# A change to a kernel

A Trainium2 kernel in raw Bass for eight cores. Each change is traced through the code before it is run; then its result is given, and at the end why.

## The inputs

From the reference program:

~~~python
kernel_name = 'mk_seq_preln_d1_jaxref_2048_3bf881'
def setup_inputs(seed: int = 0):
    np.random.seed(seed)
    _w = jnp.asarray
    def _L0_attn_setup():
        import jax, jax.numpy as jnp
        import numpy as np
        HIDDEN = 2048
        NUM_HEADS = 16
        HEAD_DIM = HIDDEN // NUM_HEADS
        RANK = 64
        BATCH = 1
        SEQ = 2048
        key = jax.random.key(seed)
        k1, k2, k3, k4, k5 = jax.random.split(key, 5)
        s_in = 0.02
        return {'hidden_states': jax.random.normal(k1, (BATCH, SEQ, HIDDEN), jnp.float32), 'Wq': jax.random.normal(k2, (RANK, HIDDEN), jnp.float32) * s_in, 'Wk': jax.random.normal(k3, (RANK, HIDDEN), jnp.float32) * s_in, 'Wv': jax.random.normal(k4, (HIDDEN, HIDDEN), jnp.float32) * s_in, 'Wo': jax.random.normal(k5, (HIDDEN, HIDDEN), jnp.float32) * s_in}
    _L0_attn_in = _L0_attn_setup()
    def _L0_ffn_setup():
        import jax, jax.numpy as jnp
        import numpy as np
        B, S, D, H = (4, 2048, 2048, 8192)
        def fwht(x):
            orig_shape = x.shape
            n = orig_shape[-1]
            x = x.reshape(-1, n)
            h = 1
            while h < n:
                xb = x.reshape(-1, n // (2 * h), 2, h)
                a = xb[:, :, 0, :]
                b = xb[:, :, 1, :]
                x = jnp.stack([a + b, a - b], axis=2).reshape(-1, n)
                h *= 2
            scale = jnp.asarray(1.0 / np.sqrt(n), dtype=x.dtype)
            return (x * scale).reshape(orig_shape)
        key = jax.random.key(seed)
        kx, k1, k2, k3 = jax.random.split(key, 4)
        x = jax.random.normal(kx, (B, S, D), dtype=jnp.float32)
        W1 = jax.random.normal(k1, (H, D), dtype=jnp.float32) * (1.0 / np.sqrt(D))
        W2 = jax.random.normal(k2, (D, H), dtype=jnp.float32) * (1.0 / np.sqrt(H))
        W3 = jax.random.normal(k3, (H, D), dtype=jnp.float32) * (1.0 / np.sqrt(D))
        return {'x': x, 'W1': W1, 'W2': W2, 'W3': W3}
    _L0_ffn_in = _L0_ffn_setup()
    _d = {
        "L0_attn_hidden_states": _L0_attn_in["hidden_states"],
        "L0_attn_Wq": _L0_attn_in["Wq"],
        "L0_attn_Wk": _L0_attn_in["Wk"],
        "L0_attn_Wv": _L0_attn_in["Wv"],
        "L0_attn_Wo": _L0_attn_in["Wo"],
        "L0_ffn_W1": _L0_ffn_in["W1"],
        "L0_ffn_W2": _L0_ffn_in["W2"],
        "L0_ffn_W3": _L0_ffn_in["W3"],
    }
    _x0 = _d["L0_attn_hidden_states"]
    _d["L0_attn_hidden_states"] = jax.random.normal(jax.random.fold_in(jax.random.key(seed), 1), (2, 4096, 2048), dtype=_x0.dtype)
    del _x0
    return _d
~~~

## The kernel

This version passes the check below. Parts that the changes do not touch are left out, as marked.

~~~python
import numpy as np
import ml_dtypes
import concourse.bass as bass
import concourse.mybir as mybir
from concourse.bass_utils import run_bass_kernel_spmd
from contextlib import ExitStack
F32 = mybir.dt.float32
BF16 = mybir.dt.bfloat16
U8 = mybir.dt.uint8
AF = mybir.ActivationFunctionType
ALU = mybir.AluOpType
AX = mybir.AxisListType.X
D = 2048
S = 4096
HD = 8192
NJ = S // 128
NG = NJ // 4
OWN = 1024
NI = OWN // 128
NA = HD // 128
EPS = 1e-5
FWHT_SCALE = 1.0 / float(np.sqrt(HD))
KB = 1024
TAIL = NA - 4
UNITS = ([(a + da, tt) for a in range(0, TAIL, 2) for tt in range(2) for da in range(2)]
         + [(a, tt) for tt in range(2) for a in range(TAIL, NA)])
UNIT_OF = {at: u for u, at in enumerate(UNITS)}
def build_program():
    nc = bass.Bass("TRN2", target_bir_lowering=False)
    xT = nc.dram_tensor("xT", [NJ, 128, D], F32, kind="ExternalInput").ap()
    wqkH = nc.dram_tensor("wqkH", [128, 16 * 128], F32, kind="ExternalInput").ap()
    wvH = nc.dram_tensor("wvH", [16, 128, 16 * 128], F32, kind="ExternalInput").ap()
    woH = nc.dram_tensor("woH", [4, 128, 4 * D], F32, kind="ExternalInput").ap()
    w1H = nc.dram_tensor("w1H", [NA, 128, 16 * 128], F32, kind="ExternalInput").ap()
    w3H = nc.dram_tensor("w3H", [NA, 128, 16 * 128], F32, kind="ExternalInput").ap()
    w2H = nc.dram_tensor("w2H", [64, 128, 4 * 512], F32, kind="ExternalInput").ap()
    h64p_in = nc.dram_tensor("h64p", [128, 128], BF16, kind="ExternalInput").ap()
    idt_in = nc.dram_tensor("idt", [128, 128], BF16, kind="ExternalInput").ap()
    out = nc.dram_tensor("out", [OWN, D], F32, kind="ExternalOutput").ap()
    x2_dram = nc.dram_tensor("x2_scratch", [OWN, D], F32, kind="Internal").ap()
    es = ExitStack()
    with es:
        def sb(name, shape, dtype):
            return es.enter_context(nc.sbuf_tensor(name, shape, dtype))
        def sem(name):
            return es.enter_context(nc.semaphore(name))
        def sems(name, n):
            return [sem(f"{name}{i}") for i in range(n)]
        idt = sb("idt_t", [128, 128], BF16)
        h64p = sb("h64p_t", [128, 128], BF16)
        onesf = sb("onesf", [128, 1], F32)
        eps_t = sb("eps_t", [128, 1], F32)
        bn = [sb(f"bn{i}", [128, 4, 6], F32) for i in range(2)]
        mv = sb("mv", [128, NJ, 2], F32)
        lnv = sb("lnv", [128, NJ], F32)
        rstd = sb("rstd", [128, NJ], F32)
        mx = sb("mx", [128, 8, NG + 1], F32)
        m_bf = sb("m_bf", [128, 8], BF16)
        linv = sb("linv", [128, 8], F32)
        pacc = sb("pacc", [128, 512], F32)
        lo_f = [pacc[:, :], sb("lo1", [128, 512], F32)[:, :]]
        ar = sb("arena", [128, 202 * KB], U8)
        R0, R1, R2, R3 = 0, 128 * KB, 160 * KB, 192 * KB
        def carve(off, dtype, *shape):
            nb = int(np.prod(shape)) * mybir.dt.size(dtype)
            ap = ar[:, off:off + nb].bitcast(dtype)
            if len(shape) == 2:
                ap = ap.rearrange("p (c t) -> p c t", c=shape[0], t=shape[1])
            if len(shape) == 3:
                ap = ap.rearrange("p (b c t) -> p b c t", b=shape[0], c=shape[1], t=shape[2])
            return ap
        y_tok = carve(R0, BF16, 4, NJ, 512)
        wo_sb = carve(R0, BF16, 16, D)
        u_sb = carve(R0 + 64 * KB, BF16, 16, OWN)
        y2n = [carve(R0 + (96 + 4 * i) * KB, BF16, 16, 128) for i in range(2)]
        xb = [carve(R0 + (104 + 8 * i) * KB, F32, 4, 512) for i in range(3)]
        hp = carve(R0, BF16, 64, OWN)
        pt = carve(R1, BF16, NJ, 512)
        wqk = carve(R1, BF16, 16, 128)
        wqk_f = carve(R1 + 4 * KB, F32, 16, 128)
        avg = carve(R1 + 12 * KB, F32, 128)
        kt = [carve(R1 + 13 * KB + KB * i, BF16, 4, 128) for i in range(2)]
        y2 = carve(R1, BF16, 16, OWN)
        yT = [carve(R2 + 16 * KB * i, BF16, 16, 512) for i in range(2)]
        z_sb = carve(R2, BF16, 16, OWN)
        w1_sb = [carve(R2 + 8 * KB * i, BF16, 16, 128) for i in range(4)]
        w3_sb = [carve(R2 + 8 * KB * i + 4 * KB, BF16, 16, 128) for i in range(4)]
        w2_sb = [carve(R2 + 4 * KB * i if i < 8 else R1 + 4 * KB * (i - 8), BF16, 4, 512)
                 for i in range(16)]
        kf = carve(R3, BF16, S)
        qf = carve(R3 + 8 * KB, BF16, OWN)
        wv_sb = [carve(R3, BF16, 16, 128), carve(R3 + 4 * KB, BF16, 16, 128),
                 carve(R0 + 96 * KB, BF16, 16, 128), carve(R0 + 100 * KB, BF16, 16, 128)]
        wv_early = [carve(R0 + 88 * KB, BF16, 16, 128), carve(R0 + 92 * KB, BF16, 16, 128)]
        sg = [carve(R3 + KB * i, BF16, 512) for i in range(6)]
        h1s = [carve(R3 + 6 * KB + 2 * KB * i, BF16, OWN) for i in range(2)]
        x3 = [carve(R3 + 2 * KB * i, F32, 512) for i in range(4)]
        pair = [es.enter_context(nc.psum_tensor(f"pp{i}", [128, 1024], F32)) for i in range(4)]
        bank = [pair[i // 2][:, (i % 2) * 512:(i % 2 + 1) * 512] for i in range(8)]
        bank_t = [b.bitcast(BF16).rearrange("p (c t) -> p c t", c=8, t=128) for b in bank]
        bank_bf = [b.bitcast(BF16) for b in bank]
        s_cst = sem("s_cst")
        s_idt = sem("s_idt")
        s_wqk = sem("s_wqk")
        s_wm = sem("s_wm")
        s_wc = sem("s_wc")
        s_x = sems("s_xld", NJ)
        s_bn = sem("s_bn")
        s_mv = sem("s_mv")
        s_rs = sem("s_rs")
        s_nmD = sem("s_nmD")
        s_T = sem("s_T")
        s_Te = sem("s_Te")
        s_K = sem("s_K")
        s_ks = sem("s_ks")
        s_kT = sem("s_kT")
        s_kf = sem("s_kf")
        s_S = sem("s_S")
        s_rm = sem("s_rm")
        s_mb = sem("s_mb")
        s_tr = sem("s_tr")
        s_aug = sem("s_aug")
        s_ST = sem("s_ST")
        s_exp = sem("s_exp")
        s_ay = sem("s_ay")
        s_z = sem("s_z")
        s_lred = sem("s_lred")
        s_l = sem("s_l")
        s_linv = sem("s_linv")
        s_wv = sems("s_wv", 4)
        s_v = sem("s_v")
        s_u = sem("s_u")
        s_wo = sems("s_wo", 4)
        s_wom = sem("s_wom")
        s_xb = sems("s_xb", 3)
# ... lines 136 to 139 left out
        s_y2n = sem("s_y2n")
        s_xst = sems("s_xst", 3)
        s_y2t = sem("s_y2t")
        s_w1 = sems("s_w1_", 4)
        s_w3 = sems("s_w3_", 4)
        s_g = sem("s_g")
        s_lm = sem("s_lm")
        s_silu = sem("s_silu")
        s_hid = sem("s_hid")
        s_h = sem("s_h")
        s_h1e = sem("s_h1e")
        s_lo = sem("s_lo")
        s_sc = sem("s_sc")
        s_sct = sems("s_sct", 2)
        s_h64 = sem("s_h64")
        s_h2e = sem("s_h2e")
        s_h2d = sem("s_h2d")
        s_w2 = sems("s_w2_", 16)
        s_w2m = sem("s_w2m")
        s_dn = sem("s_dn")
        s_x2l = sems("s_x2l", 4)
        s_x3 = sem("s_x3")
        s_out = sems("s_out", 4)
        N_CST = 4
        LAST = (NG - 1) * 512
        M1 = NJ + 4
        def wv_buf(i):
            return wv_early[i - 2] if i in (2, 3) else wv_sb[i % 4]
        def burst_base(i):
            return 4 if i < 18 else 0
        def kf_count(g):
            return g + 1 + min(g + 1, 2)
        def pool_program(e):
            def load_x(jc):
                e.dma_start(out=y_tok[:, :, jc, :],
                            in_=xT[jc, :, :].rearrange("p (b t) -> p b t", b=4, t=512)).then_inc(s_x[jc], 16)
            for jc in range(NJ):
                load_x(jc)
            def load_wv(i):
                e.dma_start(out=wv_buf(i).rearrange("p c q -> p (c q)"),
                            in_=wvH[i, :, :]).then_inc(s_wv[i % 4], 16)
            def load_wo(q):
                e.dma_start(out=wo_sb[:, 4 * q:4 * q + 4, :].rearrange("p c o -> p (c o)"),
                            in_=woH[q, :, :]).then_inc(s_wo[q], 16)
            e.wait_ge(s_ST, 32)
            load_wv(0)
            load_wv(1)
            e.wait_ge(s_ay, 20)
            load_wo(0)
            load_wo(1)
            e.wait_ge(s_ay, 24)
            load_wo(2)
            load_wo(3)
            e.wait_ge(s_ay, 28)
            load_wv(2)
            load_wv(3)
            for i in range(4, 16):
                if i == 6:
                    e.wait_ge(s_ay, 32)
                e.wait_ge(s_v, i - 3)
                load_wv(i)
            for a in range(NA):
                if a == 0:
                    e.wait_ge(s_v, 16)
                if a >= 4:
                    e.wait_ge(s_g, UNIT_OF[a - 4, 1] + 1)
                e.dma_start(out=w1_sb[a % 4].rearrange("p c q -> p (c q)"),
                            in_=w1H[a, :, :]).then_inc(s_w1[a % 4], 16)
                if a >= 4:
                    e.wait_ge(s_lm, UNIT_OF[a - 4, 1] + 1)
                e.dma_start(out=w3_sb[a % 4].rearrange("p c q -> p (c q)"),
                            in_=w3H[a, :, :]).then_inc(s_w3[a % 4], 16)
            for q in range(64):
                if q < 8:
                    if q % 2 == 0:
                        e.wait_ge(s_g, UNIT_OF[60 + q // 2, 1] + 1)
                    else:
                        e.wait_ge(s_lm, UNIT_OF[60 + q // 2, 1] + 1)
                elif q < 16:
                    e.wait_ge(s_lm, 128)
                else:
                    ob, bq = divmod(q, 16)
                    e.wait_ge(s_w2m, (2 * ob - 1) * 16 + bq + 1)
                e.dma_start(out=w2_sb[q % 16].rearrange("p c o -> p (c o)"),
                            in_=w2H[q, :, :]).then_inc(s_w2[q % 16], 16)
        def sp_program(e):
            e.dma_start(out=wqk_f.rearrange("p c q -> p (c q)"), in_=wqkH[:, :]).then_inc(s_wqk, 16)
            e.dma_start(out=idt[:, :], in_=idt_in[:, :]).then_inc(s_idt, 16)
            e.dma_start(out=h64p[:, :], in_=h64p_in[:, :]).then_inc(s_idt, 16)
            def load_xb(ic):
                e.dma_start(out=xb[ic % 3].rearrange("p b t -> p (b t)"),
                            in_=xT[ic, :, :]).then_inc(s_xb[ic % 3], 16)
            e.wait_ge(s_ay, 32)
            for ic in range(3):
                load_xb(ic)
            for ic in range(NI):
                e.wait_ge(s_x2, 4 * ic + 4)
                e.dma_start(out=x2_dram[ic * 128:(ic + 1) * 128, :],
                            in_=xb[ic % 3].rearrange("p b t -> p (b t)")).then_inc(s_xst[ic % 3], 16)
                e.wait_ge(s_y2n, ic + 1)
                if ic >= 1:
                    e.wait_ge(s_y2t, 16 * ic)
                e.dma_start_transpose(out=y2[:, :, ic * 128:(ic + 1) * 128],
                                      in_=y2n[ic % 2].rearrange("p c t -> p (c t)")).then_inc(s_y2t, 16)
                if ic + 3 < NI:
                    e.wait_ge(s_xst[ic % 3], 16 * (ic // 3 + 1))
                    load_xb(ic + 3)
            e.wait_ge(s_xst[0], 48)
            e.wait_ge(s_xst[1], 48)
            e.wait_ge(s_xst[2], 32)
            e.wait_ge(s_wom, 32)
            e.wait_ge(s_y2t, 16 * NI)
            for m in range(30):
                e.wait_ge(s_h1e, 4 * m + 4)
                for da in range(2):
                    for s in range(2):
                        row = s * 64 + 2 * m + da
                        e.dma_start(out=hp[row:row + 1, :, :],
                                    in_=h1s[s][da * 64:(da + 1) * 64, :]).then_inc(s_sc, 16)
            for tt in range(2):
                e.wait_ge(s_h1e, 4 * (30 + tt) + 4)
                for j in range(2):
                    for da in range(2):
                        row = TAIL + 2 * j + da
                        e.dma_start(out=hp[row:row + 1, :, tt * 512:(tt + 1) * 512],
                                    in_=h1s[0][da * 64:(da + 1) * 64, j * 512:(j + 1) * 512]
                                    ).then_inc(s_sct[tt], 16)
            e.wait_ge(s_sc, 64 * 30)
            for tt in range(2):
                e.wait_ge(s_sct[tt], 128)
            e.wait_ge(s_h, 256)
            for n in range(32):
                p, tc = divmod(n, 4)
                ob, tg = divmod(p, 2)
                tch = tg * 4 + tc
                if n >= 4:
                    e.wait_ge(s_out[n % 4], 16 * (n // 4))
                e.dma_start(out=x3[n % 4],
                            in_=x2_dram[tch * 128:(tch + 1) * 128,
                                        ob * 512:(ob + 1) * 512]).then_inc(s_x2l[n % 4], 16)
            for k in range(4):
                e.wait_ge(s_out[k], 16 * 8)
        def act_program(e):
            def rs(b):
                two = slice(2 * b, 2 * b + 2)
                e.wait_ge(s_mv, 2 * b + 2)
                e.activation(lnv[:, two], mv[:, two, 1], AF.Ln, bias=eps_t[:, :]).then_inc(s_rs, 1)
                e.wait_ge(s_rs, 2 * b + 1)
                e.activation(rstd[:, two], lnv[:, two], AF.Exp, scale=-0.5).then_inc(s_rs, 1)
            def t_evict(jc):
                g, j4 = divmod(jc, 4)
                if g >= 2 and j4 == 0:
                    e.wait_ge(s_K, 4 * (g - 1))
                for h in range(2):
                    n = 2 * jc + h
                    e.wait_ge(s_T, n + 1)
                    e.copy(yT[g % 2][:, 8 * h:8 * h + 8, j4 * 128:(j4 + 1) * 128],
                           bank_t[n % 4]).then_inc(s_Te, 1)
            def k_scale(jc):
                g, j4 = divmod(jc, 4)
                w = 128 if g < 2 else 64
                e.wait_ge(s_rs, 2 * (jc // 2) + 2)
                e.wait_ge(s_K, 2 * (jc // 2) + 2)
                if g >= 2 and j4 == 0:
                    e.wait_ge(s_kT, g - 1)
                e.activation(kt[g % 2][:, j4, 0:w], bank[4][:, j4 * 128:j4 * 128 + w], AF.Identity,
                             scale=rstd[:, jc:jc + 1]).then_inc(s_ks, 1)
            def kf_evict(g):
                e.wait_ge(s_kT, g + 1)
                cols = slice(g * 512, (g + 1) * 512)
                if g < 2:
                    e.copy(qf[0:64, cols], bank_bf[5][0:64, 0:512]).then_inc(s_kf, 1)
                    e.copy(kf[0:64, cols], bank_bf[5][64:128, 0:512]).then_inc(s_kf, 1)
                else:
                    e.copy(kf[0:64, cols], bank_bf[5][0:64, 0:512]).then_inc(s_kf, 1)
            def kf_evict_pair(h):
                e.wait_ge(s_kT, NG + h)
                e.copy(kf[0:64, LAST + 256 * h:LAST + 256 * (h + 1)],
                       bank_bf[5][0:64, 256 * h:256 * (h + 1)]).then_inc(s_kf, 1)
            e.wait_ge(s_cst, N_CST)
            for slot in range(1, NJ):
                t_evict(slot - 1)
                if slot % 2 == 0:
                    rs((slot - 2) // 2)
                if slot % 2 == 1 and slot >= 3:
                    k_scale(slot - 3)
                    k_scale(slot - 2)
                if slot % 4 == 3 and slot >= 7:
                    kf_evict((slot - 7) // 4)
            t_evict(NJ - 1)
            kf_evict_pair(0)
# ... lines 331 to 334 left out
            for hf in range(2):
                if hf == 1:
                    e.wait_ge(s_ay, 16)
                    e.wait_ge(s_lred, 8)
                for jp in range(16):
                    e.wait_ge(s_ST, 16 * hf + jp + 1)
                    e.activation(pt[:, 2 * jp:2 * jp + 2, :], pair[jp % 2][:, :],
                                 AF.Exp).then_inc(s_exp, 1)
                for dc in range(16):
                    e.wait_ge(s_ay, 16 * hf + dc + 1)
                    b = 4 + dc if dc < 4 else dc % 4
                    e.copy(z_sb[:, dc, hf * 512:(hf + 1) * 512], bank[b]).then_inc(s_z, 1)
            for i in range(16):
                e.wait_ge(s_v, i + 1)
                e.copy(u_sb[:, i, :], pair[i % 4][:, :]).then_inc(s_u, 1)
            def rs2(ic):
                e.wait_ge(s_mv2, ic + 1)
                e.activation(lnv[:, ic:ic + 1], mv[:, ic, 1:2], AF.Ln, bias=eps_t[:, :]).then_inc(s_rs2, 1)
                e.wait_ge(s_rs2, 2 * ic + 1)
                e.activation(rstd[:, ic:ic + 1], lnv[:, ic:ic + 1], AF.Exp, scale=-0.5).then_inc(s_rs2, 1)
            for ic in range(NI):
                rs2(ic)
            def silu(u):
                e.wait_ge(s_g, u + 1)
                if u >= 6:
                    e.wait_ge(s_h, 8 * ((u - 6) // 4 + 1))
                e.activation(sg[u % 6], bank[u % 2], AF.Silu).then_inc(s_silu, 1)
            def scatter_upper(tt):
                e.wait_ge(s_h1e, 4 * (30 + tt) + 4)
                for j in range(2):
                    for da in range(2):
                        row = 64 + TAIL + 2 * j + da
                        e.dma_start(out=hp[row:row + 1, :, tt * 512:(tt + 1) * 512],
                                    in_=h1s[1][da * 64:(da + 1) * 64, j * 512:(j + 1) * 512]
                                    ).then_inc(s_sct[tt], 16)
            def lo_copy(m):
                e.wait_ge(s_h, 8 * m + 8)
                if m >= 1:
                    e.wait_ge(s_h1e, 4 * m)
                for j in range(2):
                    e.copy(lo_f[j], bank[4 + 2 * j]).then_inc(s_lo, 1)
# ... lines 376 to 382 left out
            def h2_evict(i):
                for j in range(2):
                    t = 2 * i + j
                    cols = slice((i // 16) * 512, (i // 16) * 512 + 512)
                    k = t % 32
                    e.wait_ge(s_h64, 4 * t + 4)
                    e.activation(hp[:, 2 * k, cols], bank[burst_base(i) + 2 * j], AF.Copy,
                                 scale=FWHT_SCALE).then_inc(s_h2e, 1)
            for i in range(4):
                h2_evict(i)
            lo_copy(31)
            for i in range(4, 6):
                h2_evict(i)
            scatter_upper(1)
            for i in range(6, 32):
                h2_evict(i)
            for n in range(32):
                p, tc = divmod(n, 4)
                ob, tg = divmod(p, 2)
                tch = tg * 4 + tc
                e.wait_ge(s_x3, n + 1)
                e.dma_start(out=out[tch * 128:(tch + 1) * 128, ob * 512:(ob + 1) * 512],
                            in_=x3[n % 4]).then_inc(s_out[n % 4], 16)
        def dve_program(e):
            e.memset(onesf[:, :], 1.0).then_inc(s_cst, 1)
            e.memset(eps_t[:, :], EPS).then_inc(s_cst, 1)
            e.memset(avg, 1.0 / D).then_inc(s_cst, 1)
            e.memset(kf[64:65, :], 1.0).then_inc(s_cst, 1)
            def center():
                e.wait_ge(s_wm, 1)
                e.tensor_tensor(wqk, wqk_f, bank[7][:, 0:128].unsqueeze(1).broadcast_to([128, 16, 128]),
                                ALU.subtract).then_inc(s_wc, 1)
            def stats(jc):
                e.wait_ge(s_x[jc], 16)
                for b in range(4):
                    e.bn_stats(bn[jc % 2][:, b, :], y_tok[:, b, jc, :]).then_inc(s_bn, 1)
                e.wait_ge(s_bn, 4 * jc + 4)
                e.bn_aggr(mv[:, jc, :], bn[jc % 2][:, :, :]).then_inc(s_mv, 1)
            def norm(jc):
                e.wait_ge(s_rs, 2 * (jc // 2) + 2)
                e.wait_ge(s_T, 2 * jc + 2)
                yv = y_tok[:, :, jc, :]
                e.tensor_scalar(yv, yv, mv[:, jc, 0:1], rstd[:, jc:jc + 1],
                                ALU.subtract, ALU.mult).then_inc(s_nmD, 1)
            def row_max(n, ic, g, b):
                e.wait_ge(s_S, n + 1)
                e.reduce_max(mx[:, ic, g:g + 1], bank[b], axis=AX).then_inc(s_rm, 1)
            def row_max_pair(h):
                for k in range(2):
                    e.wait_ge(s_S, NJ - 4 + 4 * h + 2 * k + 2)
                    e.reduce_max(mx[:, 2 * k:2 * k + 2, NG - 1 + h:NG + h],
                                 bank[2 * h + k].rearrange("p (i t) -> p i t", i=2, t=256),
                                 axis=AX).then_inc(s_rm, 2)
            def max_row(hf, b):
                e.wait_ge(s_rm, M1 + 32 * hf)
                e.reduce_max(m_bf[:, 4 * hf:4 * hf + 4], mx[:, 4 * hf:4 * hf + 4, 0:NG + 1 - hf],
                             axis=AX).then_inc(s_mb, 1)
                e.wait_ge(s_tr, hf + 1)
                e.tensor_scalar_mul(qf[64:65, hf * 512:(hf + 1) * 512], bank_bf[b][0:1, 0:512],
                                    -1.0).then_inc(s_aug, 1)
            def l_reduce(hf, k):
                e.wait_ge(s_exp, 16 * hf + 16)
                if hf == 1:
                    e.wait_ge(s_l, 1)
                e.reduce_sum(pacc[:, 64 * k:64 * k + 64],
                             pt[:, :, 64 * k:64 * k + 64].rearrange("p j i -> p i j"),
                             axis=AX).then_inc(s_lred, 1)
            def l_inverse(hf):
                e.wait_ge(s_l, hf + 1)
                e.reciprocal(linv[:, 4 * hf:4 * hf + 4], bank[4][:, 0:4]).then_inc(s_linv, 1)
            def row_max0(n):
                row_max(n, n % 4, n // 4, 6 + n % 2)
            for slot in range(NJ):
                stats(slot)
                if slot == 1:
                    center()
                if slot >= 8:
                    row_max0(slot - 8)
            row_max0(NJ - 8)
            row_max0(NJ - 7)
            norm(0)
            row_max0(NJ - 6)
            row_max0(NJ - 5)
            norm(1)
            row_max_pair(0)
            row_max_pair(1)
            max_row(0, 4)
            for jc in range(2, NJ):
                norm(jc)
            for k in range(8):
                for m in range(4 * k, 4 * k + 4):
                    row_max(M1 + m, 4 + m // 8, m % 8, 4 + m % 4)
                l_reduce(0, k)
            max_row(1, 5)
            l_inverse(0)
            for k in range(8):
                l_reduce(1, k)
            l_inverse(1)
            def norm2(ic):
                e.wait_ge(s_rs2, 2 * ic + 2)
                if ic >= 2:
                    e.wait_ge(s_y2t, 16 * (ic - 1))
                e.tensor_scalar(y2n[ic % 2].rearrange("p c t -> p (c t)"),
                                xb[ic % 3].rearrange("p b t -> p (b t)"),
                                mv[:, ic, 0:1], rstd[:, ic:ic + 1],
                                ALU.subtract, ALU.mult).then_inc(s_y2n, 1)
            e.wait_ge(s_v, 16)
            for ic in range(NI):
                e.wait_ge(s_xb[ic % 3], 16 * (ic // 3 + 1))
                for ob in range(4):
                    n = 4 * ic + ob
                    xv = xb[ic % 3][:, ob, :]
                    e.wait_ge(s_wom, n + 1)
                    if n == 0:
                        e.wait_ge(s_linv, 2)
# ... lines 498 to 501 left out
                    e.wait_ge(s_x2, n + 1)
                    e.bn_stats(bn[ic % 2][:, ob, :], xv).then_inc(s_bn2, 1)
                e.wait_ge(s_bn2, 4 * ic + 4)
                e.bn_aggr(mv[:, ic, :], bn[ic % 2][:, :, :]).then_inc(s_mv2, 1)
            norm2(NI - 1)
            def combine(m):
                e.wait_ge(s_h, 8 * m + 8)
                if 1 <= m <= 30:
                    e.wait_ge(s_sc, 64 * m)
                if m == 31:
                    e.wait_ge(s_sct[0], 128)
                for j in range(2):
                    cols = slice(j * 512, (j + 1) * 512)
                    bank_b = bank[4 + 2 * j + 1]
                    e.wait_ge(s_lo, 2 * m + j + 1)
                    e.tensor_tensor(h1s[0][:, cols], lo_f[j], bank_b, ALU.add).then_inc(s_h1e, 1)
                    e.tensor_tensor(h1s[1][:, cols], lo_f[j], bank_b, ALU.subtract).then_inc(s_h1e, 1)
# ... lines 519 to 523 left out
                    combine(u // 4)
            def h2_evict(i):
                for j in range(2):
                    t = 2 * i + j
                    cols = slice((i // 16) * 512, (i // 16) * 512 + 512)
                    k = t % 32
                    e.wait_ge(s_h64, 4 * t + 4)
                    e.tensor_scalar_mul(hp[:, 2 * k + 1, cols], bank[burst_base(i) + 2 * j + 1],
                                        FWHT_SCALE).then_inc(s_h2d, 1)
            def residual(n):
                p, tc = divmod(n, 4)
                e.wait_ge(s_dn, n + 1)
                e.wait_ge(s_x2l[n % 4], 16 * (n // 4 + 1))
                e.tensor_tensor(x3[n % 4], x3[n % 4], bank[4 * (p % 2) + tc], ALU.add).then_inc(s_x3, 1)
            for i in range(4):
                h2_evict(i)
            combine(31)
            for i in range(4, 18):
                h2_evict(i)
            for n in range(4):
                residual(n)
            for i in range(18, 32):
                h2_evict(i)
            for n in range(4, 32):
                residual(n)
        def pe_program(e):
            def y_cols(jc, dc):
                return y_tok[:, dc // 4, jc, (dc % 4) * 128:(dc % 4 + 1) * 128]
            def transposes(jc):
                e.wait_ge(s_x[jc], 16)
                for h in range(2):
                    n = 2 * jc + h
                    if n >= 4:
                        e.wait_ge(s_Te, n - 3)
                    for c in range(8):
                        mm = e.transpose(bank_t[n % 4][:, c, :], y_cols(jc, 8 * h + c), idt[:, :])
                    mm.then_inc(s_T, 1)
            def center_mean():
                e.wait_ge(s_wqk, 16)
                e.wait_ge(s_cst, N_CST)
                for c in range(16):
                    mm = e.matmul(bank[7][:, 0:128], avg, wqk_f[:, c, :], start=(c == 0), stop=(c == 15))
                mm.then_inc(s_wm, 1)
            def k_tok(jc):
                g, j4 = divmod(jc, 4)
                w = 128 if g < 2 else 64
                if jc == 0:
                    e.wait_ge(s_wc, 1)
                e.wait_ge(s_Te, 2 * jc + 2)
                if jc >= 2 and jc % 2 == 0:
                    e.wait_ge(s_ks, jc)
                for c in range(16):
                    mm = e.matmul(bank[4][:, j4 * 128:j4 * 128 + w],
                                  yT[g % 2][:, c, j4 * 128:(j4 + 1) * 128], wqk[:, c, 128 - w:128],
                                  start=(c == 0), stop=(c == 15))
                mm.then_inc(s_K, 1)
            def k_transpose(g):
                w = 128 if g < 2 else 64
                e.wait_ge(s_ks, 4 * g + 4)
                if g >= 1:
                    e.wait_ge(s_kf, kf_count(g - 1))
                for j4 in range(4):
                    mm = e.transpose(bank_bf[5][0:w, j4 * 128:(j4 + 1) * 128], kt[g % 2][:, j4, 0:w], idt[:, :])
                mm.then_inc(s_kT, 1)
            def score(n, ii, j, b):
                e.matmul(bank[b], qf[0:64, ii * 128:(ii + 1) * 128], kf[0:64, j * 512:(j + 1) * 512],
                         start=True, stop=True).then_inc(s_S, 1)
            def score0(g, ic):
                n = 4 * g + ic
                if ic == 0:
                    e.wait_ge(s_kf, kf_count(g))
                if n >= 2:
                    e.wait_ge(s_rm, n - 1)
                score(n, ic, g, 6 + n % 2)
            def max_transpose(hf, b):
                e.wait_ge(s_mb, hf + 1)
                for ic in range(4):
                    mm = e.transpose(bank_bf[b][0:1, ic * 128:(ic + 1) * 128],
                                     m_bf[:, 4 * hf + ic:4 * hf + ic + 1], idt[:, :])
                mm.then_inc(s_tr, 1)
            def scores_t(hf, jp):
                if jp >= 2:
                    e.wait_ge(s_exp, 16 * hf + jp - 1)
                for h in range(2):
                    jc = 2 * jp + h
                    mm = e.matmul(bank[2 * (jp % 2) + h], kf[0:65, jc * 128:(jc + 1) * 128],
                                  qf[0:65, hf * 512:(hf + 1) * 512], start=True, stop=True)
                mm.then_inc(s_ST, 1)
            def l_matmul(hf):
                e.wait_ge(s_lred, 8 * hf + 8)
                for ic in range(4):
                    mm = e.matmul(bank[4][:, ic:ic + 1], pacc[:, ic * 128:(ic + 1) * 128], onesf[:, :],
                                  start=True, stop=True)
                mm.then_inc(s_l, 1)
            e.wait_ge(s_idt, 32)
            def k_transpose_pair(h):
                e.wait_ge(s_ks, NJ - 2 + 2 * h)
                e.wait_ge(s_kf, kf_count(NG - 2) + h)
                for j4 in (2 * h, 2 * h + 1):
                    mm = e.transpose(bank_bf[5][0:64, j4 * 128:(j4 + 1) * 128], kt[(NG - 1) % 2][:, j4, 0:64],
                                     idt[:, :])
                mm.then_inc(s_kT, 1)
            def score0_pair(h):
                e.wait_ge(s_kf, kf_count(NG - 2) + 1 + h)
                e.wait_ge(s_Te, 2 * NJ)
                for ic in range(4):
                    e.matmul(bank[2 * h + ic // 2][:, (ic % 2) * 256:(ic % 2 + 1) * 256],
                             qf[0:64, ic * 128:(ic + 1) * 128],
                             kf[0:64, LAST + 256 * h:LAST + 256 * (h + 1)],
                             start=True, stop=True).then_inc(s_S, 1)
            for slot in range(NJ):
                if slot == 1:
                    center_mean()
                if slot >= 2:
                    k_tok(slot - 2)
                if slot % 4 == 2 and slot >= 6:
                    k_transpose((slot - 6) // 4)
                if slot >= 8:
                    score0(*divmod(slot - 8, 4))
                transposes(slot)
            k_tok(NJ - 2)
            k_transpose_pair(0)
            score0(NG - 2, 0)
            score0(NG - 2, 1)
            k_tok(NJ - 1)
            score0(NG - 2, 2)
            score0(NG - 2, 3)
            score0_pair(0)
            k_transpose_pair(1)
            score0_pair(1)
            max_transpose(0, 4)
            for hf in range(2):
                e.wait_ge(s_aug, hf + 1)
                e.wait_ge(s_rm, M1 + 32 * hf)
                if hf == 0:
                    e.wait_ge(s_Te, 64)
                else:
                    e.wait_ge(s_z, 14)
                scores_t(hf, 0)
                if hf == 1:
                    e.wait_ge(s_z, 16)
                    e.wait_ge(s_linv, 1)
                scores_t(hf, 1)
                for jp in range(16):
                    e.wait_ge(s_exp, 16 * hf + jp + 1)
                    for jc in (2 * jp, 2 * jp + 1):
                        if hf == 0:
                            e.wait_ge(s_nmD, jc + 1)
                        for dc in range(4):
                            mm = e.matmul(bank[4 + dc], y_cols(jc, dc), pt[:, jc, :],
                                          start=(jc == 0), stop=(jc == NJ - 1))
                            if jc == NJ - 1:
                                mm.then_inc(s_ay, 1)
                    if jp + 2 < 16:
                        scores_t(hf, jp + 2)
                for dc in range(4, 16):
                    if dc >= 8:
                        e.wait_ge(s_z, 16 * hf + dc - 3)
                    for jc in range(NJ):
                        mm = e.matmul(bank[dc % 4], y_cols(jc, dc), pt[:, jc, :],
                                      start=(jc == 0), stop=(jc == NJ - 1))
                    mm.then_inc(s_ay, 1)
                    if hf == 0 and dc < 12:
                        for m in range(4 * (dc - 4), 4 * (dc - 4) + 4):
                            if m < 4:
                                e.wait_ge(s_z, m + 1)
                            else:
                                e.wait_ge(s_rm, M1 + m - 3)
                            score(M1 + m, 4 + m // 8, m % 8, 4 + m % 4)
                    if hf == 0 and dc == 13:
                        e.wait_ge(s_rm, M1 + 32)
                        max_transpose(1, 5)
                    if dc == 13:
                        e.wait_ge(s_z, 16 * hf + 4)
                        l_matmul(hf)
            for i in range(16):
                e.wait_ge(s_wv[i % 4], 16 * (i // 4 + 1))
                if i == 2:
                    e.wait_ge(s_linv, 2)
                if i >= 4:
                    e.wait_ge(s_u, i - 3)
                for c in range(16):
                    if i == 0:
                        e.wait_ge(s_z, 16 + max(c + 1, 14))
                    if i == 1 and c == 0:
                        e.wait_ge(s_z, 32)
                    for hf in range(2):
                        mm = e.matmul(bank[2 * (i % 4) + hf], wv_buf(i)[:, c, :],
                                      z_sb[:, c, hf * 512:(hf + 1) * 512],
                                      start=(c == 0), stop=(c == 15))
                mm.then_inc(s_v, 1)
            for ic in range(NI):
                for ob in range(4):
                    n = 4 * ic + ob
                    if n >= 6:
                        e.wait_ge(s_x2, n - 5)
                    for c in range(16):
                        if n == 0:
                            if c % 4 == 0:
                                e.wait_ge(s_wo[c // 4], 16)
                            e.wait_ge(s_u, max(c + 1, 13))
                        mm = e.matmul(bank[n % 6], u_sb[:, c, ic * 128:(ic + 1) * 128],
                                      wo_sb[:, c, ob * 512:(ob + 1) * 512],
                                      start=(c == 0), stop=(c == 15))
                    mm.then_inc(s_wom, 1)
            def had(m):
                lo, hi = slice(0, 64), slice(64, 128)
                e.wait_ge(s_hid, 4 * m + 4)
                if m >= 1:
                    e.wait_ge(s_h1e, 4 * m)
                for j in range(2):
                    bank_a, bank_b = bank[4 + 2 * j], bank[4 + 2 * j + 1]
                    x, y = sg[(4 * m + 2 * j) % 6], sg[(4 * m + 2 * j + 1) % 6]
                    e.matmul(bank_a[lo, :], h64p[lo, 0:64], x[lo, :], start=True, stop=True).then_inc(s_h, 1)
                    e.matmul(bank_b[lo, :], h64p[hi, 64:128], x[hi, :], start=True, stop=True).then_inc(s_h, 1)
                    e.matmul(bank_a[hi, :], h64p[lo, 0:64], y[lo, :], start=True, stop=True).then_inc(s_h, 1)
                    e.matmul(bank_b[hi, :], h64p[hi, 64:128], y[hi, :], start=True, stop=True).then_inc(s_h, 1)
            for u in range(128):
                a, tt = UNITS[u]
                e.wait_ge(s_w1[a % 4], 16 * (a // 4 + 1))
                e.wait_ge(s_y2t, 64 * tt + 64)
                if u < 2:
                    e.wait_ge(s_x2, 31 + u)
                else:
                    e.wait_ge(s_silu, u - 1)
                for c in range(16):
                    mm = e.matmul(bank[u % 2], w1_sb[a % 4][:, c, :], y2[:, c, tt * 512:(tt + 1) * 512],
# ... lines 751 to 824 left out
            for i in range(16):
                e.wait_ge(s_h2e, min(2 * (i + 16) + 2, 64) if i else 36)
                e.wait_ge(s_h2d, 2 * (i + 16) + 2 if i else 36)
                for b in range(4 * i, 4 * i + 4):
                    down(1, b)
                if 18 + i < 32:
                    if i == 0:
                        e.wait_ge(s_x3, 4)
                    else:
                        e.wait_ge(s_h2e, 2 * (17 + i) + 2)
                        e.wait_ge(s_h2d, 2 * (17 + i) + 2)
# ... lines 836 to 839 left out
        with nc.Block() as block:
# ... lines 841 to 844 left out
            block.tensor(pe_program)
    return nc
def _hadamard(n):
    h = np.array([[1.0]], dtype=np.float32)
    while h.shape[0] < n:
        h = np.block([[h, h], [h, -h]])
    return h
def _down_rows():
    rows = np.empty((64, 128), dtype=np.int64)
    a = np.arange(64) * 128
    for k in range(32):
        rows[2 * k, 0:64] = a + 2 * k
        rows[2 * k, 64:128] = a + 2 * k + 1
        rows[2 * k + 1, 0:64] = a + 64 + 2 * k + 1
        rows[2 * k + 1, 64:128] = a + 64 + 2 * k
    return rows
def prep_inputs(L0_attn_hidden_states, L0_attn_Wq, L0_attn_Wk, L0_attn_Wv,
                L0_attn_Wo, L0_ffn_W1, L0_ffn_W2, L0_ffn_W3):
# ... lines 863 to 869 left out
    base = {
        "wqkH": np.ascontiguousarray(
            wqkT.reshape(16, 128, 128).transpose(1, 0, 2).reshape(128, 16 * 128)),
        "wvH": np.ascontiguousarray(
            wvT.reshape(16, 128, 16, 128).transpose(2, 1, 0, 3).reshape(16, 128, 16 * 128)),
        "woH": np.ascontiguousarray(
            woT.reshape(4, 4, 128, D).transpose(0, 2, 1, 3).reshape(4, 128, 4 * D)),
        "w1H": np.ascontiguousarray(
# ... lines 878 to 880 left out
        "w2H": np.ascontiguousarray(
            w2T[_down_rows()].reshape(16, 4, 128, 4, 512).transpose(3, 0, 2, 1, 4).reshape(64, 128, 4 * 512)),
        "idt": np.eye(128, dtype=ml_dtypes.bfloat16),
    }
    h64 = _hadamard(64)
# ... lines 886 to 890 left out
    for core in range(8):
        b, r = core // 4, core % 4
        m = dict(base)
        m["xT"] = np.ascontiguousarray(np.roll(x[b], -r * OWN, axis=0).reshape(NJ, 128, D))
        in_maps.append(m)
    return in_maps
def kernel(**inputs):
    in_maps = prep_inputs(**inputs)
    nc = build_program()
    res = run_bass_kernel_spmd(nc, in_maps, core_ids=list(range(8)))
    out = np.empty((2, S, D), dtype=np.float32)
    for core in range(8):
        b, r = core // 4, core % 4
        out[b, r * OWN:(r + 1) * OWN, :] = res.results[core]["out"]
    return out
~~~

## The check

Each version is built for the chip and then run in the instruction-level simulator with its race detector on. The run must end, and the outputs must be finite and agree with the reference within bounds. A version can fail by a data race, a semaphore race, a deadlock, NaN or inf, wrong values, a read of memory that it has not written, or a refusal by the build. The simulator fills memory that was never written with NaN and refuses most reads of bytes that still belong to an earlier tile. The race detector takes semaphore waits and drains, with what follows from them, as order. Queue order serves between TensorE's matmuls and transposes, except in the row-tile case below; on another engine it does not order a compute instruction's write after an earlier compute instruction's read, whatever the distance. It also counts as data races, when nothing orders them, two engines on one PSUM bank and 32-partition quadrant, reads included; two matmuls from different row tiles of one tiling mode into one bank and quadrant; and two Pool instructions in which different Q7 cores both read or both write the same 16 partitions, the cores being counted from each operand's start partition. A wait on an engine's compute instruction covers its earlier compute instructions. Most reads of SBUF or PSUM bytes last written under another tensor's name are refused, padding included.

## Change 1, to the kernel above

~~~diff
--- before.py
+++ after.py
@@ -69,7 +69,7 @@
             if len(shape) == 3:
                 ap = ap.rearrange("p (b c t) -> p b c t", b=shape[0], c=shape[1], t=shape[2])
             return ap
-        y_tok = carve(R0, BF16, 4, NJ, 512)
+        y_tok = carve(R0, BF16, NJ, D)
         wo_sb = carve(R0, BF16, 16, D)
         u_sb = carve(R0 + 64 * KB, BF16, 16, OWN)
         y2n = [carve(R0 + (96 + 4 * i) * KB, BF16, 16, 128) for i in range(2)]
@@ -91,7 +91,6 @@
         qf = carve(R3 + 8 * KB, BF16, OWN)
         wv_sb = [carve(R3, BF16, 16, 128), carve(R3 + 4 * KB, BF16, 16, 128),
                  carve(R0 + 96 * KB, BF16, 16, 128), carve(R0 + 100 * KB, BF16, 16, 128)]
-        wv_early = [carve(R0 + 88 * KB, BF16, 16, 128), carve(R0 + 92 * KB, BF16, 16, 128)]
         sg = [carve(R3 + KB * i, BF16, 512) for i in range(6)]
         h1s = [carve(R3 + 6 * KB + 2 * KB * i, BF16, OWN) for i in range(2)]
         x3 = [carve(R3 + 2 * KB * i, F32, 512) for i in range(4)]
@@ -164,40 +163,34 @@
         LAST = (NG - 1) * 512
         M1 = NJ + 4
         def wv_buf(i):
-            return wv_early[i - 2] if i in (2, 3) else wv_sb[i % 4]
+            return wv_sb[i % 4]
         def burst_base(i):
             return 4 if i < 18 else 0
         def kf_count(g):
             return g + 1 + min(g + 1, 2)
         def pool_program(e):
             def load_x(jc):
-                e.dma_start(out=y_tok[:, :, jc, :],
-                            in_=xT[jc, :, :].rearrange("p (b t) -> p b t", b=4, t=512)).then_inc(s_x[jc], 16)
+                e.dma_start(out=y_tok[:, jc, :], in_=xT[jc, :, :]).then_inc(s_x[jc], 16)
             for jc in range(NJ):
                 load_x(jc)
             def load_wv(i):
                 e.dma_start(out=wv_buf(i).rearrange("p c q -> p (c q)"),
                             in_=wvH[i, :, :]).then_inc(s_wv[i % 4], 16)
-            def load_wo(q):
-                e.dma_start(out=wo_sb[:, 4 * q:4 * q + 4, :].rearrange("p c o -> p (c o)"),
-                            in_=woH[q, :, :]).then_inc(s_wo[q], 16)
+            def load_wo(c):
+                e.dma_start(out=wo_sb[:, c, :],
+                            in_=woH[c // 4, :, (c % 4) * D:(c % 4 + 1) * D]).then_inc(s_wo[c // 4], 16)
             e.wait_ge(s_ST, 32)
             load_wv(0)
             load_wv(1)
-            e.wait_ge(s_ay, 20)
-            load_wo(0)
-            load_wo(1)
-            e.wait_ge(s_ay, 24)
-            load_wo(2)
-            load_wo(3)
-            e.wait_ge(s_ay, 28)
+            e.wait_ge(s_ay, 32)
             load_wv(2)
             load_wv(3)
             for i in range(4, 16):
-                if i == 6:
-                    e.wait_ge(s_ay, 32)
+                load_wo(i - 4)
                 e.wait_ge(s_v, i - 3)
                 load_wv(i)
+            for c in range(12, 16):
+                load_wo(c)
             for a in range(NA):
                 if a == 0:
                     e.wait_ge(s_v, 16)
@@ -223,13 +216,14 @@
                 e.dma_start(out=w2_sb[q % 16].rearrange("p c o -> p (c o)"),
                             in_=w2H[q, :, :]).then_inc(s_w2[q % 16], 16)
         def sp_program(e):
+            e.dma_start(out=idt[:, :], in_=idt_in[:, :]).then_inc(s_idt, 16)
+            e.wait_ge(s_x[0], 16)
             e.dma_start(out=wqk_f.rearrange("p c q -> p (c q)"), in_=wqkH[:, :]).then_inc(s_wqk, 16)
-            e.dma_start(out=idt[:, :], in_=idt_in[:, :]).then_inc(s_idt, 16)
             e.dma_start(out=h64p[:, :], in_=h64p_in[:, :]).then_inc(s_idt, 16)
             def load_xb(ic):
                 e.dma_start(out=xb[ic % 3].rearrange("p b t -> p (b t)"),
                             in_=xT[ic, :, :]).then_inc(s_xb[ic % 3], 16)
-            e.wait_ge(s_ay, 32)
+            e.wait_ge(s_v, 6)
             for ic in range(3):
                 load_xb(ic)
             for ic in range(NI):
@@ -415,13 +409,13 @@
             def stats(jc):
                 e.wait_ge(s_x[jc], 16)
                 for b in range(4):
-                    e.bn_stats(bn[jc % 2][:, b, :], y_tok[:, b, jc, :]).then_inc(s_bn, 1)
+                    e.bn_stats(bn[jc % 2][:, b, :], y_tok[:, jc, 512 * b:512 * b + 512]).then_inc(s_bn, 1)
                 e.wait_ge(s_bn, 4 * jc + 4)
                 e.bn_aggr(mv[:, jc, :], bn[jc % 2][:, :, :]).then_inc(s_mv, 1)
             def norm(jc):
                 e.wait_ge(s_rs, 2 * (jc // 2) + 2)
                 e.wait_ge(s_T, 2 * jc + 2)
-                yv = y_tok[:, :, jc, :]
+                yv = y_tok[:, jc, :]
                 e.tensor_scalar(yv, yv, mv[:, jc, 0:1], rstd[:, jc:jc + 1],
                                 ALU.subtract, ALU.mult).then_inc(s_nmD, 1)
             def row_max(n, ic, g, b):
@@ -437,6 +431,8 @@
                 e.wait_ge(s_rm, M1 + 32 * hf)
                 e.reduce_max(m_bf[:, 4 * hf:4 * hf + 4], mx[:, 4 * hf:4 * hf + 4, 0:NG + 1 - hf],
                              axis=AX).then_inc(s_mb, 1)
+                if hf == 0:
+                    norm(0)
                 e.wait_ge(s_tr, hf + 1)
                 e.tensor_scalar_mul(qf[64:65, hf * 512:(hf + 1) * 512], bank_bf[b][0:1, 0:512],
                                     -1.0).then_inc(s_aug, 1)
@@ -454,20 +450,18 @@
                 row_max(n, n % 4, n // 4, 6 + n % 2)
             for slot in range(NJ):
                 stats(slot)
-                if slot == 1:
+                if slot == 2:
                     center()
                 if slot >= 8:
                     row_max0(slot - 8)
             row_max0(NJ - 8)
             row_max0(NJ - 7)
-            norm(0)
             row_max0(NJ - 6)
             row_max0(NJ - 5)
-            norm(1)
             row_max_pair(0)
             row_max_pair(1)
             max_row(0, 4)
-            for jc in range(2, NJ):
+            for jc in range(1, NJ):
                 norm(jc)
             for k in range(8):
                 for m in range(4 * k, 4 * k + 4):
@@ -548,7 +542,7 @@
                 residual(n)
         def pe_program(e):
             def y_cols(jc, dc):
-                return y_tok[:, dc // 4, jc, (dc % 4) * 128:(dc % 4 + 1) * 128]
+                return y_tok[:, jc, dc * 128:(dc + 1) * 128]
             def transposes(jc):
                 e.wait_ge(s_x[jc], 16)
                 for h in range(2):
@@ -615,7 +609,7 @@
                     mm = e.matmul(bank[4][:, ic:ic + 1], pacc[:, ic * 128:(ic + 1) * 128], onesf[:, :],
                                   start=True, stop=True)
                 mm.then_inc(s_l, 1)
-            e.wait_ge(s_idt, 32)
+            e.wait_ge(s_idt, 16)
             def k_transpose_pair(h):
                 e.wait_ge(s_ks, NJ - 2 + 2 * h)
                 e.wait_ge(s_kf, kf_count(NG - 2) + h)
@@ -632,9 +626,11 @@
                              kf[0:64, LAST + 256 * h:LAST + 256 * (h + 1)],
                              start=True, stop=True).then_inc(s_S, 1)
             for slot in range(NJ):
-                if slot == 1:
+                if slot == 2:
                     center_mean()
-                if slot >= 2:
+                if slot == 3:
+                    k_tok(0)
+                if slot >= 3:
                     k_tok(slot - 2)
                 if slot % 4 == 2 and slot >= 6:
                     k_transpose((slot - 6) // 4)
@@ -644,8 +640,8 @@
             k_tok(NJ - 2)
             k_transpose_pair(0)
             score0(NG - 2, 0)
+            k_tok(NJ - 1)
             score0(NG - 2, 1)
-            k_tok(NJ - 1)
             score0(NG - 2, 2)
             score0(NG - 2, 3)
             score0_pair(0)
@@ -720,7 +716,7 @@
                     for c in range(16):
                         if n == 0:
                             if c % 4 == 0:
-                                e.wait_ge(s_wo[c // 4], 16)
+                                e.wait_ge(s_wo[c // 4], 64)
                             e.wait_ge(s_u, max(c + 1, 13))
                         mm = e.matmul(bank[n % 6], u_sb[:, c, ic * 128:(ic + 1) * 128],
                                       wo_sb[:, c, ob * 512:(ob + 1) * 512],
~~~

### Trace

1. Hunks in order.
 - `y_tok` goes from [4, NJ, 512] to [NJ, D]; the size stays 32·2048·2 = 128 KB at R0.
 - `wv_early` (R0+88 KB, R0+92 KB) goes; `wv_buf(i)` is `wv_sb[i % 4]`.
 - Pool: `load_x` writes `y_tok[:, jc, :]`; `load_wo(c)` is one chunk of 4 KB with four increments per `s_wo[c // 4]`; waits `s_ay` 20, 24, 28 go, and the 32 moves before `load_wv(2)`.
 - SP: `idt` is loaded first, then a wait `s_x[0]` 16, then `wqk_f`, then `h64p`; `load_xb` waits `s_v` 6 in place of `s_ay` 32.
 - DVE: `stats`, `norm` indexing; `norm(0)` moves into `max_row(0, 4)`; `center` moves to slot 2; `norm(1)` joins the loop.
 - PE: `y_cols` indexing; the start wait becomes `s_idt` 16; `center_mean` at slot 2, `k_tok(0)` at slot 3; `k_tok(NJ - 1)` one score earlier; `s_wo` waits for 64.

2. The `y_tok` layout. `load_x(0)` writes bytes 0..4 KB, `load_x(15)` 60..64 KB, `load_x(31)` 124..128 KB. `stats` reads `y_tok[:, jc, 512*b:512*b+512]`, four groups of 512. `y_cols(jc, dc)` reads columns dc·128..; dc = 15 ends at 2048. The old form put dc // 4 in the block dim and (dc % 4)·128 inside, the same column. In `norm`, `yv` is [128, 2048] read and written at identical addresses, so no shifted overlap arises. The load casts F32 to BF16 on the Pool queue, which is where casting DMAs belong.

3. Does anything now overwrite `y_tok` while the second half still reads it? In the new layout each dc reads all 32 rows, so all 128 KB is live until `s_ay` 32. `wv_sb[2]` and `[3]` (96..104 KB) load after `e.wait_ge(s_ay, 32)`. `load_wo(0..15)` (0..64 KB) come later on the same queue, behind that wait. `u_sb` (64..96 KB) is written after `s_v` 1, which PE issues after its last `s_ay` matmul. `xb` (104..128 KB) is written after `s_v` 6, and a wait on PE's sixth v group covers its earlier matmuls. DVE's norms are covered through PE's `s_nmD` waits. `wv_sb[0]`, `[1]` at R3 still wait for `s_ST` 32, the last reader of `kf`. This closes.

4. The wv ring. `load_wv(4)` waits `s_v` 1, so group 0 has finished with buffer 0; `load_wv(9)` waits 6, so group 5 is finished; `load_wv(15)` waits 12. PE had waited the earlier increments of `s_wv[i % 4]` by then, so each semaphore has one DMA in flight. For i = 2, 3 PE waits 16 on `s_wv[2]`, `s_wv[3]`, which the loads after `s_ay` 32 raise. No cycle: `load_wo(i - 4)` needs nothing from PE that is pending.

5. The wo counts. c = 0..3 raise `s_wo[0]` by 4·16 = 64, and c = 12..15 raise `s_wo[3]` by 64. PE waits 64, the full total of all four DMAs, so sharing is harmless here. The source `woH[c // 4, :, (c % 4) * D:...]` matches destination chunk c, as the host's layout [4, 128, 4·D] gives. Closed by `e.wait_ge(s_wo[c // 4], 64)`.

6. The early slots. PE: slot 0 and 1 transposes; slot 2 `center_mean` (waits `s_wqk`, `s_cst`), then transposes(2) with `s_Te` 1 and 2, from ACT's slot 1 `t_evict(0)`. DVE slot 2: `stats(2)`, then `center` waits `s_wm` 1. PE slot 3: `k_tok(0)` waits `s_wc` 1 and `s_Te` 2, `k_tok(1)` waits `s_Te` 4. ACT at slot 3 does `t_evict(2)` (`s_T` 6, from PE slot 2) and then `k_scale(0)` waiting `s_K` 2, given by PE slot 3. From slot 4 on, `k_tok(2)` waits `s_ks` 2 as before. Bank 7 is read by `center` before PE's scores use it at slot 9, with `s_wc` waited in between. No deadlock.

7. The tail. `k_tok(31)` needs `s_Te` 64. ACT reaches `t_evict(31)` after slot 31's `kf_evict(6)`, which needs `s_kT` 7 from PE slot 30. `k_tok(31)` writes bank 4; the only bank 4 reads then due, `k_scale(30)` and on, need `s_K` 32, and `k_tok(30)` waited `s_ks` 30. Part of ACT's tail is left out. `norm(0)` inside `max_row(0, 4)` waits `s_rs` 2 and `s_T` 2, long met; the `s_nmD` order stays 0, 1, 2..31, and PE waits `s_nmD` jc + 1 before using the row. Closed.

8. `s_idt`. Who increments it, and what can meet the new wait? SP runs `idt ... .then_inc(s_idt, 16)`, then `e.wait_ge(s_x[0], 16)`, then `wqk_f`, then `h64p ... .then_inc(s_idt, 16)`. PE runs `e.wait_ge(s_idt, 16)`. The total is 32, so 16 is an intermediate value.
 Does the `s_x[0]` wait order the two loads? It is raised by Pool's DMA of xT[0]; nothing in that chain waits for `idt`. SP never waits on `s_idt`. So `h64p` can be issued with `idt` still in flight, or before PE's wait has passed. The Trainium skill's DMA page says that two DMAs in flight on one semaphore let a wait pass early, because each SDMA engine posts its own +1, and that completion is not FIFO per issuing engine. So the 16 can be met by increments of either DMA. In the version before, the wait was for 32, the total, which only both DMAs complete. This is a semaphore race at PE's first wait.

9. What else rested on 32? `had` reads `h64p[lo, 0:64]` and `h64p[hi, 64:128]` in the FFN. Its printed waits are `s_hid`, `s_h1e`; the main loop's are `s_w1`, `s_y2t`, `s_x2`, `s_silu`. None is on `s_idt`: SP's later waits are on other semaphores, and `s_wqk` belongs to a different DMA. PE's removed wait of 32 covered it directly. Lines 751 to 824 are left out, so a later wait cannot be excluded there. `idt` in `transposes(0)` is not surely complete.

10. Weighing. Layout, rings, slots and tail hold. The fault is `e.wait_ge(s_idt, 16)` against two unordered increments of 16. It stands at the very start and does not depend on left-out lines. In a typical run the timing would give right values, since `h64p` lands far ahead of its use, so the failure should come from the race detector rather than from the numbers. The forecast is a semaphore race on `s_idt`, with a data race on `idt` as the alternative report.

Verdict before the run: it fails with a semaphore race (chance of passing: 7 in 100).

### Result

The version failed with a semaphore race.

~~~text
SemaphoreRace: SP (I-506) increments semaphore 101:s_idt from 16 to 32 and is not ordered after PE (I-3566)'s wait for it >= 16, which can be met by SP (I-503) (incremented it to 16) and also by this update: on hardware the wait may pass after either.
~~~

## Trying a fix

Steps 8 and 9 found it: I-503 is the `idt` load, I-506 the `h64p` load that takes `s_idt` from 16 to 32, I-3566 PE's wait for 16. Moving `h64p` to `s_wqk`, awaited at 32 in `center_mean`, also covers `had`.

~~~diff
--- before.py
+++ after.py
@@ -220,5 +220,5 @@
             e.wait_ge(s_x[0], 16)
             e.dma_start(out=wqk_f.rearrange("p c q -> p (c q)"), in_=wqkH[:, :]).then_inc(s_wqk, 16)
-            e.dma_start(out=h64p[:, :], in_=h64p_in[:, :]).then_inc(s_idt, 16)
+            e.dma_start(out=h64p[:, :], in_=h64p_in[:, :]).then_inc(s_wqk, 16)
             def load_xb(ic):
                 e.dma_start(out=xb[ic % 3].rearrange("p b t -> p (b t)"),
@@ -554,5 +554,5 @@
                     mm.then_inc(s_T, 1)
             def center_mean():
-                e.wait_ge(s_wqk, 16)
+                e.wait_ge(s_wqk, 32)
                 e.wait_ge(s_cst, N_CST)
                 for c in range(16):
~~~

`s_idt` now has one load and one wait for its full 16. `s_wqk` totals 32, and `center_mean` waits for all of it, so both `wqk_f` and `h64p` have landed before PE goes on to `had`. SP issues both loads without needing PE, so no cycle arises. The remaining risks are a left-out wait on `s_wqk` and a second fault hidden by the first; the printed orders for layout, rings and tail show none. Chance of passing: 91 in 100.

The patched version passed the check.

The run confirms that the patched version passes the check in the simulator; it was not run on a chip. The patch cures the fault and keeps PE's early start on `idt` alone. It gives up a little: `center_mean` now also waits for `h64p`, which it does not read. A separate semaphore for `h64p`, awaited before the first `had`, would avoid that. The absence of a left-out wait on `s_wqk` was a guess.

## Why change 1 failed

A wait for at least a count is safe against a later increment that could fill the count in place of a counted one only if that increment is ordered after the wait, or after the increments that the wait counted. The message applies this rule, and the Trainium skill's DMA page gives the reason on the chip: increments of a later DMA can fill the count before an earlier one has landed. Before the change, the wait for the full 32 protected these lines. A chip could therefore transpose with a partly loaded `idt`; that harm is possible, not run.

The trace in hindsight. Step 8 decided it, by setting the lowered wait against the total and finding that the `s_x[0]` wait orders nothing for `idt`. The patched version also covers `h64p`, read by `had`, through the wait for 32 on `s_wqk`. Steps 7 and 9 leaned in part on left-out lines and said so. The patched version's pass agrees with steps 2 to 7 on the layout, the `wv` ring, the `wo` counts, the slots and the tail, in the simulator.

To carry over. When a wait is lowered to part of the total that several DMAs add to one semaphore, check that something orders the later increments after that wait or after the increments it counts, and that the buffers the old total covered still have a wait before their first read.
